# A change to a kernel

A Trainium2 kernel in raw Bass. Each change is traced through the code before it is run; then its result is given, and at the end why.

## The inputs

From the reference program:

~~~python
kernel_name = 'mk_adj_preln_d1_adj_r2_c4dc38'
_drawn_inputs = setup_inputs
def setup_inputs(seed: int=0):
    np.random.seed(seed)
    _w = jnp.asarray
    def _rec_inputs():
        import jax
        import jax.numpy as jnp
        _gk = jax.random.key(seed)
        x = 7.22e-05 + 1 * jax.random.normal(jax.random.fold_in(_gk, 1), (64, 128, 128), jnp.float32)
        _w = (1.0 + jnp.arange(128, dtype=jnp.float32)) ** (-0.5)
        _w = _w / _w.mean()
        _pij = jnp.clip(0.0625 * _w[:, None] * _w[None, :], 0.0, 1.0)
        _a = jax.random.uniform(jax.random.fold_in(_gk, 2), (64, 128, 128)) < _pij
        _af = _a.astype(jnp.float32)
        adj = _af
        _nm = jnp.ones((64, 128), dtype=bool)
        nodemask = jnp.where(_nm, 1.0, 0.0).astype(jnp.float32)
        return (x, adj, nodemask)
    x, adj, nodemask = _rec_inputs()
    def _L0_gnn_setup():
        import jax, jax.numpy as jnp
        import numpy as np
        B, N, D, C, L = (64, 256, 128, 128, 5)
        EDGE_P = 0.02
        def _gru_cell(m, h, w_ih, w_hh, b_ih, b_hh):
            gi = m @ w_ih.T + b_ih
            gh = h @ w_hh.T + b_hh
            i_r, i_z, i_n = jnp.split(gi, 3, axis=-1)
            h_r, h_z, h_n = jnp.split(gh, 3, axis=-1)
            r = jax.nn.sigmoid(i_r + h_r)
            z = jax.nn.sigmoid(i_z + h_z)
            n = jnp.tanh(i_n + r * h_n)
            return (1.0 - z) * n + z * h
        key = jax.random.key(seed)
        ks = jax.random.split(key, 8)
        x = jax.random.normal(ks[0], (B, N, D), dtype=jnp.float32)
        adj = (jax.random.uniform(ks[1], (B, N, N)) < EDGE_P).astype(jnp.float32)
        mask = jnp.ones((B, N), dtype=jnp.float32)
        s = 1.0 / np.sqrt(C).astype(np.float32)
        weight = jax.random.uniform(ks[2], (L, C, C), minval=-s, maxval=s, dtype=jnp.float32)
        w_ih = jax.random.uniform(ks[3], (3 * C, C), minval=-s, maxval=s, dtype=jnp.float32)
        w_hh = jax.random.uniform(ks[4], (3 * C, C), minval=-s, maxval=s, dtype=jnp.float32)
        b_ih = jax.random.uniform(ks[5], (3 * C,), minval=-s, maxval=s, dtype=jnp.float32)
        b_hh = jax.random.uniform(ks[6], (3 * C,), minval=-s, maxval=s, dtype=jnp.float32)
        return dict(x=x, adj=adj, mask=mask, weight=weight, w_ih=w_ih, w_hh=w_hh, b_ih=b_ih, b_hh=b_hh)
    _L0_gnn_all = _L0_gnn_setup()
    _L0_gnn_in = {k: v for k, v in _L0_gnn_all.items() if k in ('weight', 'w_ih', 'w_hh', 'b_ih', 'b_hh')}
    del _L0_gnn_all
    return {'x': x, 'adj': adj, 'nodemask': nodemask, 'L0_gnn_weight': _L0_gnn_in['weight'], 'L0_gnn_w_ih': _L0_gnn_in['w_ih'], 'L0_gnn_w_hh': _L0_gnn_in['w_hh'], 'L0_gnn_b_ih': _L0_gnn_in['b_ih'], 'L0_gnn_b_hh': _L0_gnn_in['b_hh']}
def setup_inputs(seed=0):
    import zlib
    import numpy as np
    out = dict(_drawn_inputs(seed))
    spreads = {}
    factors = {}
    for name, (base, spread) in spreads.items():
        noise = np.random.default_rng([zlib.crc32(name.encode()), seed]).standard_normal(out[name].shape)
        drawn = base * np.exp(spread * noise) if base else spread * noise
        out[name] = jnp.asarray(drawn.astype(out[name].dtype))
    for name, factor in factors.items():
        out[name] = (out[name] * factor).astype(out[name].dtype)
    return out
~~~

## The kernel

This version passes the check below.

~~~python
from contextlib import ExitStack
import concourse.bass as bass
from concourse import mybir
ALU = mybir.AluOpType
ACT = mybir.ActivationFunctionType
AX = mybir.AxisListType
F32 = mybir.dt.float32
F16 = mybir.dt.float16
I32 = mybir.dt.int32
P = 128
TG = 4
TILE = TG * P
GATES = 3
CG = GATES * P
EPS = 1e-05
ENTER = (3, 1, 1, 1, 1, 1, 1, 1, 1, 1, 4)
RING = 10
ADJ = 4
LN = 3
XSEM = 8
LEAD = 9
GAP = 4
STEPS = dict(moments=0, aggregate=1, inverse=1, shift=2, adjacency=2, ln0=3, ln1=4, high=5, turn=5, low=5, state=6, hp=6)
FOLDS = (-1, 1, 4, 9, 14)
EXPONENT = 0x7F800000
TOP = 2.0 ** 14
def gnn_kernel(nc, x, adj, maskT, fold_lhs, w_ihT, w_hhT, bias_ih, bias_hh, ident, out):
    B = x.shape[0]
    L = fold_lhs.shape[1]
    TILES = B // TG
    LAST = L - 1
    round_of = [g for g, count in enumerate(ENTER) for _ in range(count)]
    units = [(t, g - round_of[t]) for g in range(len(ENTER) + LAST) for t in range(TILES) if 0 <= g - round_of[t] < L]
    N = len(units)
    at = {u: K for K, u in enumerate(units)}
    inner = [sum(l < LAST for _, l in units[:K + 1]) for K in range(N)]
    plan = {
        0: dict.fromkeys(STEPS, -1),
        1: dict(STEPS, moments=-1, aggregate=-1, inverse=-1, shift=-1, adjacency=-1, ln0=-1, ln1=-1, high=-1, low=-1,
                turn=0, hp=0, state=0),
        2: dict(STEPS, moments=-1, aggregate=-1, inverse=-1, shift=-1, adjacency=0, ln0=0, ln1=0, high=0, low=0,
                turn=1, hp=0, state=1),
        3: dict(STEPS, moments=0, aggregate=0, inverse=0, shift=1, adjacency=1, ln0=1, ln1=2, high=2, low=2,
                turn=3, hp=3, state=3),
    }
    begin = N
    for t in reversed(range(len(plan), TILES)):
        begin = min(at[t, 0] - LEAD, begin - GAP)
        plan[t] = {step: begin + later for step, later in STEPS.items()}
    def due(step, K):
        return [t for t in range(TILES) if plan[t][step] == K]
    ends = {}
    for t in range(TILES):
        ends[t] = min(at[t, LAST] + 2, N - 1) if t < TILES - 1 else N
    ending = {K: [t for t in ends if ends[t] == K] for K in range(N + 1)}
    folding = {FOLDS[l]: l for l in range(1, L)}
    x_t = x.rearrange("(t g) n d -> t n g d", g=TG)
    adj_t = adj.rearrange("(t g) i j -> t i g j", g=TG)
    out_t = out.rearrange("(t g) n d -> t n g d", g=TG)
    with ExitStack() as ctx:
        def sb(name, shape, dt=F32):
            return ctx.enter_context(nc.sbuf_tensor(name, shape, dt))
        def bank(name):
            return ctx.enter_context(nc.psum_tensor(name, [P, TILE], F32))
        def sem(name):
            return ctx.enter_context(nc.semaphore(name))
        x_all = sb("x_all", [P, TILES, TILE])
        adj_in = sb("adj_in", [P, ADJ, TILE])
        mask_sb = sb("mask_sb", [P, B])
        ident_sb = sb("ident_sb", [P, P])
        ones = sb("ones", [P, P])
        blank = sb("blank", [P, TILE], F16)
        fold_in = sb("fold_in", [P, L * P])
        wih_sb = sb("wih_sb", [P, CG])
        whh_sb = sb("whh_sb", [P, CG])
        table_warm = sb("table_warm", [P, 1])
        u_hi = sb("u_hi", [P, CG], F16)
        u_lo = sb("u_lo", [P, CG], F16)
        v_hi = sb("v_hi", [P, L, CG], F16)
        v_lo = sb("v_lo", [P, L, CG], F16)
        b_ih = sb("b_ih", [P, GATES])
        b_hh = sb("b_hh", [P, GATES])
        b_sum = sb("b_sum", [P, GATES])
        b_hn = sb("b_hn", [P, 1])
        w_max = sb("w_max", [P, 3])
        w_bound = sb("w_bound", [P, 2])
        top = sb("top", [P, 1])
        power = sb("power", [P, 1], I32)
        unscale = sb("unscale", [P, 1])
        scale = sb("scale", [P, 1])
        bn = sb("bn", [P, 2, TG, 6])
        mean_var = sb("mean_var", [P, 2, TG, 2])
        var_eps = sb("var_eps", [P, 2, TG])
        eps = sb("eps", [P, TG])
        neg_half = sb("neg_half", [P, TG])
        rstd = sb("rstd", [P, 2, TG])
        shift = sb("shift", [P, 2, TG])
        h0 = sb("h0", [P, LN, TILE])
        a = sb("a", [P, RING, TILE], F16)
        h = sb("h", [P, RING, TILE])
        hp = ctx.enter_context(nc.sbuf_tensor("hp", [P, RING, 2 * TG, P], F16))
        nat = ctx.enter_context(nc.sbuf_tensor("nat", [P, RING, 2 * TG, P], F16))
        s_hi = sb("s_hi", [P, 2, TILE], F16)
        s_lo = sb("s_lo", [P, 2, TILE], F16)
        r = sb("r", [P, TILE])
        z = sb("z", [P, 2, TILE])
        rhn = sb("rhn", [P, TILE])
        zh = sb("zh", [P, 2, TILE])
        ps_r, ps_z, ps_hn = bank("ps_r"), bank("ps_z"), bank("ps_hn")
        ps_in = (bank("ps_in0"), bank("ps_in1"))
        ps_s, ps_t, ps_f = bank("ps_s"), bank("ps_t"), bank("ps_f")
        x_loaded = [sem(f"x_loaded{i}") for i in range(XSEM)]
        adj_loaded = [sem(f"adj_loaded{i}") for i in range(ADJ)]
        nat_loaded = [sem(f"nat_loaded{i}") for i in range(RING)]
        hp_loaded = [sem(f"hp_loaded{i}") for i in range(RING)]
        stored = sem("stored")
        whh_loaded, wih_loaded, fold_loaded = sem("whh_loaded"), sem("wih_loaded"), sem("fold_loaded")
        bias_loaded, mask_loaded, ident_loaded = sem("bias_loaded"), sem("mask_loaded"), sem("ident_loaded")
        blank_set = sem("blank_set")
        consts_set, w_max_done, bound_mm, top_done = sem("consts_set"), sem("w_max_done"), sem("bound_mm"), sem("top_done")
        w_bound_done, power_done, unscale_done, scale_done = sem("w_bound_done"), sem("power_done"), sem("unscale_done"), sem("scale_done")
        bias_done, u_hi_done, u_lo_done = sem("bias_done"), sem("u_hi_done"), sem("u_lo_done")
        v_mm, v_hi_done, v_lo_done = sem("v_mm"), sem("v_hi_done"), sem("v_lo_done")
        bn_done, aggr_done, var_done, rstd_done = sem("bn_done"), sem("aggr_done"), sem("var_done"), sem("rstd_done")
        shift_done, h0_done, a_done, t_mm = sem("shift_done"), sem("h0_done"), sem("a_done"), sem("t_mm")
        nat_hi_init, nat_lo_init = sem("nat_hi_init"), sem("nat_lo_init")
        h_hi_init, h_lo_init, h_init = sem("h_hi_init"), sem("h_lo_init"), sem("h_init")
        s_mm, r_mm, z_mm, in_mm, f_mm = sem("s_mm"), sem("r_mm"), sem("z_mm"), sem("in_mm"), sem("f_mm")
        s_hi_done, s_lo_done = sem("s_hi_done"), sem("s_lo_done")
        r_done, z_done, n_done = sem("r_done"), sem("z_done"), sem("n_done")
        rhn_done, npre_done, zn_done, h_done = sem("rhn_done"), sem("npre_done"), sem("zn_done"), sem("h_done")
        zh_done, out_done = sem("zh_done"), sem("out_done")
        h_hi_done, h_lo_done = sem("h_hi_done"), sem("h_lo_done")
        def ps_end(t):
            return ps_t if t >= TILES - ENTER[-1] and t % 2 else ps_f
        def block_of(tile_ap, q):
            return tile_ap[:, q * P:(q + 1) * P]
        def h_hi(t):
            return hp[:, t % RING, 0:TG].rearrange("p g c -> p (g c)")
        def h_lo(t):
            return hp[:, t % RING, TG:2 * TG].rearrange("p g c -> p (g c)")
        def nat_hi(t):
            return nat[:, t % RING, 0:TG].rearrange("p g c -> p (g c)")
        def nat_lo(t):
            return nat[:, t % RING, TG:2 * TG].rearrange("p g c -> p (g c)")
        def pair(buffer, t):
            return buffer[:, t % RING].rearrange("p g c -> p (g c)")
        block = ctx.enter_context(nc.Block())
        @block.sync
        def _(sp):
            def load_x(t):
                if t >= XSEM:
                    sp.wait_ge(x_loaded[t % XSEM], 16 * (t // XSEM))
                sp.dma_start(x_all[:, t].rearrange("p (g d) -> p g d", g=TG), x_t[t]).then_inc(x_loaded[t % XSEM], 16)
            def load_adj(t):
                if t >= ADJ:
                    sp.wait_ge(a_done, t - ADJ + 1)
                sp.dma_start(adj_in[:, t % ADJ].rearrange("p (g d) -> p g d", g=TG), adj_t[t]).then_inc(
                    adj_loaded[t % ADJ], 16)
            def transpose_first(t):
                sp.wait_ge(nat_lo_init, t + 1)
                if t >= RING:
                    sp.wait_ge(r_mm, at[t - RING, LAST] + 1)
                sp.dma_start_transpose(hp[:, t % RING], pair(nat, t)).then_inc(hp_loaded[t % RING], 16)
            def transpose(K):
                t = units[K][0]
                sp.wait_ge(h_lo_done, inner[K])
                sp.dma_start_transpose(nat[:, t % RING], pair(hp, t)).then_inc(nat_loaded[t % RING], 16)
            def store(t):
                sp.wait_ge(out_done, t + 1)
                sp.dma_start(out_t[t], x_all[:, t].rearrange("p (g d) -> p g d", g=TG)).then_inc(stored, 16)
            load_x(0)
            sp.dma_start(fold_in[:].rearrange("p (l d) -> p l d", l=L), fold_lhs).then_inc(fold_loaded, 16)
            load_x(1)
            load_adj(0)
            load_x(2)
            load_adj(1)
            load_x(3)
            load_adj(2)
            load_adj(3)
            for t in range(4, XSEM):
                load_x(t)
            for K in range(N + 3):
                if 1 <= K <= N and units[K - 1][1] < LAST:
                    transpose(K - 1)
                for t in due("hp", K):
                    transpose_first(t)
                for t in due("moments", K):
                    if t >= ADJ:
                        load_adj(t)
                    if t + ADJ >= XSEM and t + ADJ < TILES:
                        load_x(t + ADJ)
                if K:
                    for t in ending.get(K - 1, ()):
                        store(t)
            sp.wait_ge(stored, 16 * TILES)
        @block.tensor
        def _(pe):
            def three(ps, w_hi, w_lo, m_hi, m_lo, start, stop):
                nc.tensor.matmul(ps[:], w_hi, m_hi, start=start, stop=False)
                nc.tensor.matmul(ps[:], w_hi, m_lo, start=False, stop=False)
                return nc.tensor.matmul(ps[:], w_lo, m_hi, start=False, stop=stop)
            def h_product(K, k, ps):
                t = units[K][0]
                three(ps, block_of(u_hi, k), block_of(u_lo, k), h_hi(t), h_lo(t), True, k == 2)
            def h_products(K):
                t, l = units[K]
                if t == 0 and l == 0:
                    pe.wait_ge(h_lo_init, 1)
                elif l == 0:
                    pe.wait_ge(hp_loaded[t % RING], 16 * (t // RING + (t % RING > 0)))
                else:
                    pe.wait_ge(h_lo_done, inner[at[t, l - 1]])
                if K:
                    pe.wait_ge(r_done, K)
                h_product(K, 0, ps_r)
                if K:
                    pe.wait_ge(z_done, K)
                h_product(K, 1, ps_z)
                if K:
                    pe.wait_ge(rhn_done, K)
                h_product(K, 2, ps_hn)
            def s_product(K, k, ps):
                t, l = units[K]
                return three(ps, block_of(v_hi[:, l], k), block_of(v_lo[:, l], k),
                             s_hi[:, K % 2], s_lo[:, K % 2], k == 2, True)
            def aggregate(K):
                t, l = units[K]
                if l == 0:
                    pe.wait_ge(nat_lo_init, t + 1)
                    pe.wait_ge(a_done, t + 1)
                else:
                    pe.wait_ge(nat_loaded[t % RING], 16 * (t // RING * LAST + l))
                if K:
                    pe.wait_ge(s_lo_done, K)
                for q in range(TG):
                    a_q = block_of(a[:, t % RING], q)
                    nc.tensor.matmul(block_of(ps_s, q), block_of(nat_hi(t), q), a_q, start=True, stop=False)
                    last = nc.tensor.matmul(block_of(ps_s, q), block_of(nat_lo(t), q), a_q, start=False, stop=True)
                last.then_inc(s_mm, 1)
            def transpose_first(t):
                pe.wait_ge(h0_done, 2 * t + 2)
                if t:
                    pe.wait_ge(h_init, t)
                for q in range(TG):
                    last = nc.tensor.transpose(block_of(ps_t, q), block_of(h0[:, t % LN], q), ident_sb[:])
                last.then_inc(t_mm, 1)
            def transpose_last(t):
                pe.wait_ge(h_done, at[t, LAST] + 1)
                if t > TILES - ENTER[-1]:
                    pe.wait_ge(out_done, t - 1)
                elif t:
                    pe.wait_ge(out_done, t)
                for q in range(TG):
                    last = nc.tensor.transpose(block_of(ps_end(t), q), block_of(h[:, t % RING], q), ident_sb[:])
                last.then_inc(f_mm, 1)
            def fold(l):
                if l:
                    pe.wait_ge(v_lo_done, l)
                nc.tensor.matmul(ps_f[:, 0:CG], block_of(fold_in, l), wih_sb[:], start=True, stop=True).then_inc(v_mm, 1)
            def awake(count):
                for _ in range(count):
                    nc.tensor.matmul(ps_in[0][:], block_of(blank, 0), blank[:], start=True, stop=True)
            def first():
                pe.wait_ge(blank_set, 1)
                awake(18)
                pe.wait_ge(consts_set, 3)
                pe.wait_ge(w_bound_done, 1)
                nc.tensor.matmul(ps_s[:, 0:2], ones[:], w_bound[:], start=True, stop=True).then_inc(bound_mm, 1)
                pe.wait_ge(ident_loaded, 16)
                transpose_first(0)
                fold(0)
                awake(8)
                pe.wait_ge(top_done, 1)
                pe.wait_ge(u_lo_done, 1)
            first()
            for K in range(N):
                h_products(K)
                if K == 0:
                    aggregate(0)
                pe.wait_ge(s_lo_done, K + 1)
                if units[K][0] == 0:
                    pe.wait_ge(v_lo_done, units[K][1] + 1)
                s_product(K, 0, ps_r).then_inc(r_mm, 1)
                s_product(K, 1, ps_z).then_inc(z_mm, 1)
                for t in due("turn", K):
                    transpose_first(t)
                if K + 1 < N:
                    for t in ending[K]:
                        transpose_last(t)
                    aggregate(K + 1)
                if K >= 2:
                    pe.wait_ge(h_done, K - 1)
                s_product(K, 2, ps_in[K % 2]).then_inc(in_mm, 1)
                if K in folding:
                    fold(folding[K])
            for K in (N - 1, N):
                for t in ending[K]:
                    transpose_last(t)
        @block.scalar
        def _(act):
            def layernorm(t, half):
                act.wait_ge(shift_done, t + 1)
                if t >= LN:
                    act.wait_ge(nat_lo_init, t - LN + 1)
                    act.wait_ge(t_mm, t - LN + 1)
                for q in (2 * half, 2 * half + 1):
                    last = nc.scalar.activation(block_of(h0[:, t % LN], q), block_of(x_all[:, t], q), ACT.Relu,
                                                bias=shift[:, t % 2, q:q + 1], scale=rstd[:, t % 2, q:q + 1])
                last.then_inc(h0_done, 1)
            def natural_high(t):
                act.wait_ge(h0_done, 2 * t + 2)
                if t >= RING:
                    act.wait_ge(s_mm, at[t - RING, LAST] + 1)
                nc.scalar.activation(nat_hi(t), h0[:, t % LN], ACT.Relu).then_inc(nat_hi_init, 1)
            def transposed_high(t):
                act.wait_ge(t_mm, t + 1)
                nc.scalar.activation(h_hi(t), ps_t[:], ACT.Relu).then_inc(h_hi_init, 1)
            def transposed(t):
                act.wait_ge(t_mm, t + 1)
                if t == 0:
                    act.wait_ge(h_lo_init, 1)
                if t >= RING:
                    act.wait_ge(f_mm, t - RING + 1)
                nc.scalar.activation(h[:, t % RING], ps_t[:], ACT.Relu).then_inc(h_init, 1)
            def s_high(K):
                act.wait_ge(s_mm, K + 1)
                nc.scalar.copy(s_hi[:, K % 2], ps_s[:]).then_inc(s_hi_done, 1)
            def gate_r(K):
                act.wait_ge(r_mm, K + 1)
                if K:
                    act.wait_ge(rhn_done, K)
                nc.scalar.activation(r[:], ps_r[:], ACT.Sigmoid, bias=b_sum[:, 0:1], scale=unscale[:, 0:1]).then_inc(r_done, 1)
            def gate_z(K):
                act.wait_ge(z_mm, K + 1)
                if K >= 2:
                    act.wait_ge(h_done, K - 1)
                nc.scalar.activation(z[:, K % 2], ps_z[:], ACT.Sigmoid, bias=b_sum[:, 1:2], scale=unscale[:, 0:1]).then_inc(z_done, 1)
            def gate_n(K):
                act.wait_ge(npre_done, K + 1)
                nc.scalar.activation(ps_in[K % 2][:], ps_in[K % 2][:], ACT.Tanh, bias=b_ih[:, 2:3],
                                     scale=unscale[:, 0:1]).then_inc(n_done, 1)
            def state_high(K):
                act.wait_ge(h_done, K + 1)
                t = units[K][0]
                nc.scalar.copy(h_hi(t), h[:, t % RING]).then_inc(h_hi_done, 1)
            def v_high(l):
                act.wait_ge(v_mm, l + 1)
                nc.scalar.activation(v_hi[:, l], ps_f[:, 0:CG], ACT.Copy, scale=scale[:, 0:1]).then_inc(v_hi_done, 1)
            def first():
                act.dma_start(whh_sb[:], w_hhT).then_inc(whh_loaded, 16)
                act.dma_start(wih_sb[:], w_ihT).then_inc(wih_loaded, 16)
                act.wait_ge(consts_set, 2)
                nc.scalar.activation(table_warm[:], eps[:, 0:1], ACT.Sigmoid)
                layernorm(0, 0)
                layernorm(0, 1)
                transposed_high(0)
                act.wait_ge(whh_loaded, 16)
                act.wait_ge(scale_done, 1)
                nc.scalar.activation(u_hi[:], whh_sb[:], ACT.Copy, scale=scale[:, 0:1]).then_inc(u_hi_done, 1)
                natural_high(0)
                v_high(0)
                layernorm(1, 0)
                s_high(0)
                layernorm(1, 1)
                natural_high(1)
                transposed(0)
                act.wait_ge(bias_done, 2)
            first()
            for K in range(N):
                gate_r(K)
                gate_z(K)
                if K + 1 < N:
                    s_high(K + 1)
                if K and units[K - 1][1] < LAST:
                    state_high(K - 1)
                gate_n(K)
                for t in due("state", K):
                    transposed(t)
                for t in due("ln0", K):
                    layernorm(t, 0)
                for t in due("ln1", K):
                    layernorm(t, 1)
                for t in due("high", K):
                    natural_high(t)
                if K in folding:
                    v_high(folding[K])
        @block.vector
        def _(dve):
            def moments(t):
                dve.wait_ge(x_loaded[t % XSEM], 16 * (t // XSEM + 1))
                if t >= 2:
                    dve.wait_ge(aggr_done, t - 1)
                for q in range(TG):
                    last = nc.vector.bn_stats(bn[:, t % 2, q], block_of(x_all[:, t], q))
                last.then_inc(bn_done, 1)
            def aggregate(t):
                dve.wait_ge(bn_done, t + 1)
                if t >= 2:
                    dve.wait_ge(var_done, t - 1)
                    dve.wait_ge(shift_done, t - 1)
                for q in range(TG):
                    last = nc.vector.bn_aggr(mean_var[:, t % 2, q], bn[:, t % 2, q])
                last.then_inc(aggr_done, 1)
            def first_adjacency(t):
                dve.wait_ge(adj_loaded[t], 16)
                nc.vector.tensor_scalar(a[:, t], adj_in[:, t], 0.0, None, ALU.not_equal).then_inc(a_done, 1)
            def shift_of(t):
                dve.wait_ge(rstd_done, t + 1)
                if t >= 2:
                    dve.wait_ge(h0_done, 2 * (t - 1))
                nc.vector.scalar_tensor_tensor(out=shift[:, t % 2], in0=mean_var[:, t % 2, :, 0], scalar=-1.0,
                                               in1=rstd[:, t % 2], op0=ALU.mult, op1=ALU.mult).then_inc(shift_done, 1)
            def transposed_low(t):
                dve.wait_ge(h_hi_init, t + 1)
                nc.vector.scalar_tensor_tensor(out=h_lo(t), in0=ps_t[:], scalar=0.0, in1=h_hi(t),
                                               op0=ALU.max, op1=ALU.subtract).then_inc(h_lo_init, 1)
            def s_low(K):
                dve.wait_ge(s_hi_done, K + 1)
                nc.vector.tensor_tensor(s_lo[:, K % 2], ps_s[:], s_hi[:, K % 2], ALU.subtract).then_inc(s_lo_done, 1)
            def r_times_hn(K):
                dve.wait_ge(r_done, K + 1)
                nc.vector.scalar_tensor_tensor(out=rhn[:], in0=ps_hn[:], scalar=b_hn[:, 0:1], in1=r[:],
                                               op0=ALU.add, op1=ALU.mult).then_inc(rhn_done, 1)
            def n_input(K):
                dve.wait_ge(in_mm, K + 1)
                dve.wait_ge(rhn_done, K + 1)
                nc.vector.tensor_tensor(ps_in[K % 2][:], ps_in[K % 2][:], rhn[:], ALU.add).then_inc(npre_done, 1)
            def new_state(K):
                t = units[K][0]
                dve.wait_ge(n_done, K + 1)
                nc.vector.scalar_tensor_tensor(out=ps_in[K % 2][:], in0=z[:, K % 2], scalar=1.0, in1=ps_in[K % 2][:],
                                               op0=ALU.subtract, op1=ALU.mult).then_inc(zn_done, 1)
                dve.wait_ge(zh_done, K + 1)
                dve.wait_ge(zn_done, K + 1)
                nc.vector.tensor_tensor(h[:, t % RING], zh[:, K % 2], ps_in[K % 2][:], ALU.subtract).then_inc(h_done, 1)
            def final(t):
                if t == 0:
                    dve.wait_ge(mask_loaded, 16)
                dve.wait_ge(f_mm, t + 1)
                for q in range(TG):
                    x_q = block_of(x_all[:, t], q)
                    last = nc.vector.scalar_tensor_tensor(
                        out=x_q, in0=block_of(ps_end(t), q), scalar=mask_sb[:, t * TG + q:t * TG + q + 1],
                        in1=x_q, op0=ALU.mult, op1=ALU.add)
                last.then_inc(out_done, 1)
            def v_low(l):
                dve.wait_ge(v_hi_done, l + 1)
                nc.vector.scalar_tensor_tensor(out=v_lo[:, l], in0=ps_f[:, 0:CG], scalar=scale[:, 0:1], in1=v_hi[:, l],
                                               op0=ALU.mult, op1=ALU.subtract).then_inc(v_lo_done, 1)
            def weight_scale():
                dve.wait_ge(whh_loaded, 16)
                nc.vector.tensor_reduce(w_bound[:, 0:1], whh_sb[:], AX.X, ALU.max, apply_absolute_value=True)
                dve.wait_ge(wih_loaded, 16)
                nc.vector.tensor_reduce(w_max[:, 0:1], wih_sb[:], AX.X, ALU.max, apply_absolute_value=True)
                dve.wait_ge(fold_loaded, 16)
                nc.vector.tensor_reduce(w_max[:, 1:2], fold_in[:], AX.X, ALU.max,
                                        apply_absolute_value=True).then_inc(w_max_done, 1)
                dve.wait_ge(w_max_done, 1)
                nc.vector.tensor_tensor(w_bound[:, 1:2], w_max[:, 0:1], w_max[:, 1:2], ALU.mult).then_inc(w_bound_done, 1)
            def scale_from_bound():
                dve.wait_ge(bound_mm, 1)
                nc.vector.tensor_reduce(top[:], ps_s[:, 0:2], AX.X, ALU.max).then_inc(top_done, 1)
                dve.wait_ge(top_done, 1)
                nc.vector.tensor_scalar(power[:], top[:].bitcast(I32), EXPONENT, None, ALU.bitwise_and).then_inc(power_done, 1)
                dve.wait_ge(power_done, 1)
                nc.vector.tensor_scalar(unscale[:], power[:].bitcast(F32), 1.0 / TOP, 2.0 ** -100, ALU.mult,
                                        ALU.max).then_inc(unscale_done, 1)
                dve.wait_ge(unscale_done, 1)
                nc.vector.reciprocal(scale[:], unscale[:]).then_inc(scale_done, 1)
            def u_low():
                dve.wait_ge(u_hi_done, 1)
                nc.vector.scalar_tensor_tensor(out=u_lo[:], in0=whh_sb[:], scalar=scale[:, 0:1], in1=u_hi[:],
                                               op0=ALU.mult, op1=ALU.subtract).then_inc(u_lo_done, 1)
            def biases():
                dve.wait_ge(bias_loaded, 32)
                nc.vector.tensor_tensor(b_sum[:], b_ih[:], b_hh[:], ALU.add).then_inc(bias_done, 1)
                nc.vector.tensor_scalar(b_hn[:], b_hh[:, 2:3], scale[:, 0:1], None, ALU.mult).then_inc(bias_done, 1)
            def first():
                nc.vector.memset(blank[:], 0.0).then_inc(blank_set, 1)
                moments(0)
                aggregate(0)
                weight_scale()
                shift_of(0)
                moments(1)
                aggregate(1)
                scale_from_bound()
                transposed_low(0)
                u_low()
                shift_of(1)
                first_adjacency(0)
                dve.wait_ge(scale_done, 1)
                biases()
                v_low(0)
                moments(2)
                aggregate(2)
                s_low(0)
                first_adjacency(1)
                shift_of(2)
                dve.wait_ge(bias_done, 2)
            first()
            for K in range(N):
                r_times_hn(K)
                n_input(K)
                if K + 1 < N:
                    s_low(K + 1)
                for t in due("moments", K):
                    moments(t)
                for t in due("aggregate", K):
                    aggregate(t)
                for t in due("shift", K):
                    shift_of(t)
                for t in due("adjacency", K):
                    if t < ADJ:
                        first_adjacency(t)
                for t in ending[K]:
                    final(t)
                new_state(K)
                if K in folding:
                    v_low(folding[K])
            for K in (N,):
                for t in ending[K]:
                    final(t)
        @block.gpsimd
        def _(pool):
            def inverse_std(t):
                pool.wait_ge(aggr_done, t + 1)
                if t >= 2:
                    pool.wait_ge(shift_done, t - 1)
                    pool.wait_ge(h0_done, 2 * (t - 1))
                nc.gpsimd.tensor_tensor(var_eps[:, t % 2], mean_var[:, t % 2, :, 1], eps[:], ALU.add).then_inc(var_done, 1)
                pool.wait_ge(var_done, t + 1)
                nc.gpsimd.tensor_tensor(rstd[:, t % 2], var_eps[:, t % 2], neg_half[:], ALU.pow).then_inc(rstd_done, 1)
            def natural_low(t):
                pool.wait_ge(nat_hi_init, t + 1)
                nc.gpsimd.tensor_tensor(nat_lo(t), h0[:, t % LN], nat_hi(t), ALU.subtract).then_inc(nat_lo_init, 1)
            def adjacency(t):
                pool.wait_ge(adj_loaded[t % ADJ], 16 * (t // ADJ + 1))
                if t >= RING:
                    pool.wait_ge(s_mm, at[t - RING, LAST] + 1)
                nc.gpsimd.tensor_scalar(a[:, t % RING], adj_in[:, t % ADJ], 0.0, 0.0, ALU.is_equal, ALU.is_equal).then_inc(a_done, 1)
            def kept(K):
                t, l = units[K]
                pool.wait_ge(z_done, K + 1)
                if l == 0:
                    pool.wait_ge(h_init, t + 1)
                if K >= 2:
                    pool.wait_ge(h_done, K - 1)
                nc.gpsimd.tensor_tensor(zh[:, K % 2], z[:, K % 2], h[:, t % RING], ALU.mult).then_inc(zh_done, 1)
            def state_low(K):
                t = units[K][0]
                pool.wait_ge(h_hi_done, inner[K])
                nc.gpsimd.tensor_tensor(h_lo(t), h[:, t % RING], h_hi(t), ALU.subtract).then_inc(h_lo_done, 1)
            def first():
                nc.gpsimd.memset(eps[:], EPS).then_inc(consts_set, 1)
                nc.gpsimd.memset(neg_half[:], -0.5).then_inc(consts_set, 1)
                nc.gpsimd.memset(ones[:], 1.0).then_inc(consts_set, 1)
                pool.dma_start(ident_sb[:], ident).then_inc(ident_loaded, 16)
                pool.dma_start(b_ih[:], bias_ih).then_inc(bias_loaded, 16)
                pool.dma_start(b_hh[:], bias_hh).then_inc(bias_loaded, 16)
                pool.dma_start(mask_sb[:], maskT).then_inc(mask_loaded, 16)
                pool.wait_ge(consts_set, 2)
                inverse_std(0)
                inverse_std(1)
                natural_low(0)
                inverse_std(2)
                natural_low(1)
            first()
            for K in range(N):
                kept(K)
                for t in due("low", K):
                    if t < ADJ:
                        natural_low(t)
                if K and units[K - 1][1] < LAST:
                    state_low(K - 1)
                for t in due("inverse", K):
                    inverse_std(t)
                for t in due("adjacency", K):
                    if t >= ADJ:
                        adjacency(t)
                for t in due("low", K):
                    if t >= ADJ:
                        natural_low(t)
def kernel(x, adj, nodemask, L0_gnn_weight, L0_gnn_w_ih, L0_gnn_w_hh, L0_gnn_b_ih, L0_gnn_b_hh):
    import numpy as np
    import concourse.bacc as bacc
    from concourse.bass_utils import run_bass_kernel_spmd
    nc = bacc.Bacc("TRN2", target_bir_lowering=False, num_devices=1)
    laid_out = {
        "x": np.asarray(x),
        "adj": np.asarray(adj),
        "maskT": np.asarray(nodemask).T,
        "fold_lhs": np.asarray(L0_gnn_weight).transpose(2, 0, 1),
        "w_ihT": np.asarray(L0_gnn_w_ih).T,
        "w_hhT": np.asarray(L0_gnn_w_hh).T,
        "bias_ih": np.asarray(L0_gnn_b_ih).reshape(GATES, P).T,
        "bias_hh": np.asarray(L0_gnn_b_hh).reshape(GATES, P).T,
        "ident": np.eye(P, dtype=np.float32),
    }
    arrays, args = {}, []
    for name, a in laid_out.items():
        a = np.ascontiguousarray(a)
        arrays[f"in_{name}"] = a
        args.append(nc.dram_tensor(f"in_{name}", a.shape, mybir.dt.from_np(a.dtype), kind="ExternalInput").ap())
    out = nc.dram_tensor("out_0", np.asarray(x).shape, F32, kind="ExternalOutput").ap()
    gnn_kernel(nc, *args, out)
    r = run_bass_kernel_spmd(nc, [arrays], core_ids=[0])
    return r.results[0]["out_0"]
~~~

## The check

Each version is built for the chip and then run in the instruction-level simulator with its race detector on. The run must end, and the outputs must be finite and agree with the reference within bounds. A version can fail by a data race, a semaphore race, a deadlock, NaN or inf, wrong values, a read of memory that it has not written, or a refusal by the build. The simulator fills memory that was never written with NaN and refuses most reads of bytes that still belong to an earlier tile.

## Change 1, to the kernel above

~~~diff
--- before.py
+++ after.py
@@ -13,7 +13,7 @@
 GATES = 3
 CG = GATES * P
 EPS = 1e-05
-ENTER = (3, 1, 1, 1, 1, 1, 1, 1, 1, 1, 4)
+ENTER = (4, 1, 1, 1, 1, 1, 1, 1, 1, 1, 3)
 RING = 10
 ADJ = 4
 LN = 3
@@ -40,8 +40,8 @@
                 turn=0, hp=0, state=0),
         2: dict(STEPS, moments=-1, aggregate=-1, inverse=-1, shift=-1, adjacency=0, ln0=0, ln1=0, high=0, low=0,
                 turn=1, hp=0, state=1),
-        3: dict(STEPS, moments=0, aggregate=0, inverse=0, shift=1, adjacency=1, ln0=1, ln1=2, high=2, low=2,
-                turn=3, hp=3, state=3),
+        3: dict(STEPS, moments=0, aggregate=0, inverse=0, shift=0, adjacency=1, ln0=1, ln1=1, high=1, low=1,
+                turn=2, hp=1, state=2),
     }
     begin = N
     for t in reversed(range(len(plan), TILES)):
~~~

### Trace

1. Hunks.
- ENTER becomes (4,1,…,1,3): changes `round_of`, `units`, `at`, `inner`, `begin`, `ends` and the `out_done` waits in `transpose_last`.
- `plan[3]`: shift 1→0, ln1 2→1, high and low 2→1, turn 3→2, hp 3→1, state 3→2. Touches shift/rstd slot 1, h0 slot 0, nat/hp/h slot 3, ps_t.

2. New units. Tiles 0–3 enter round 0, tile t (4..12) round t−3, tiles 13–15 round 10.
Rounds: g0 K0–3 (tiles 0–3); g1 K4–8 (0–4); g2 K9–14 (0–5); g3 K15–21 (0–6); g4 K22–29 (0–7); g5 K30–34 (4–8); g6 35–39 (5–9); g7 40–44 (6–10); g8 45–49 (7–11); g9 50–54 (8–12); g10 55–61 (9–15); g11 62–67 (10–15); g12 68–72 (11–15); g13 73–76 (12–15); g14 77–79 (13–15). N=80.
at[t,0]: 3→3, 4→8, 5→14, 6→21, 7→29, 8→34, 9→39, 10→44, 11→49, 12→54, 13→59, 14→60, 15→61.

3. `begin = min(at[t, 0] - LEAD, begin - GAP)`: t15 52, t14 48, t13 44, t12 40, t11 36, t10 32, t9 28, t8 24, t7 20, t6 12, t5 5, t4 min(8−9, 1) = −1. In the passing code at[4,0]=12 (rounds of 3, 4, then tile 4 fifth at 7+4=11). Correction: g0 K0–2, g1 K3–6, g2 K7–11, so at[4,0]=11, at[5,0]=17, begin 2.

4. Plan of tile 4 now: moments −1, aggregate 0, inverse 0, shift 1, adjacency 1, ln0 2, ln1 3, high/turn/low 4, state/hp 5. Is `moments(4)` issued? The vector loop is `for K in range(N)` with `due("moments", K)`, and `first()` calls only `moments(0)`, `moments(1)`, `moments(2)`. It is never issued. On sync, `load_adj(t)` for t ≥ ADJ also sits under `due("moments", K)` with K from 0, so `load_adj(4)` and `load_x(8)` are never issued. x of tile 4 is loaded by `range(4, XSEM)`.

5. Vector, K=0: `r_times_hn(0)`, `n_input(0)`, `s_low(1)`, `moments(3)` brings bn_done to 4. `aggregate(3)` waits `bn_done` ≥ 4, var_done ≥ 2, shift_done ≥ 2, all met. `due("aggregate", 0)` is [3, 4], so `aggregate(4)` runs `dve.wait_ge(bn_done, t + 1)` = 5. The only increments of bn_done are in `moments`, on the same queue; the next is `moments(5)` at K=5, behind this wait. The count stays at 4 for ever.

6. Is anything met before that stall? Up to there the vector queue matches the passing code. `shift_of(3)`, moved to K=0, lies behind the stall and never issues; nor does `new_state(0)`, so h_done stays 0.

7. GpSimd, K=0: `kept(0)`, `natural_low(2)` (nat_hi_init ≥ 3, from scalar K=0), `inverse_std(3)` waits aggr_done ≥ 4, shift_done ≥ 2, h0_done ≥ 4, met; it writes var_eps and rstd slot 1 after `layernorm(1, 1)`. `inverse_std(4)` waits aggr_done ≥ 5, which never comes. The queue stops there, before `adjacency(4)`, whose `adj_loaded[0]` ≥ 32 would also go unmet.

8. Scalar. K=0: gates, `s_high(1)`, `gate_n(0)`, `layernorm(2, ·)`, `natural_high(2)`, as before. K=1: `gate_r(1)` (r_mm ≥ 2, rhn_done ≥ 1), `gate_z(1)`, then `s_high(2)` waits s_mm ≥ 3. Tensor `aggregate(2)` needs a_done ≥ 3; `first_adjacency(2)` is at vector K=0 behind the stall. Scalar stops, so the moved ln1, high and state steps of tile 3 never run.

9. Tensor. K=0 runs `transpose_first(1)`, `aggregate(1)`, `s_product` into ps_in0. K=1: `h_products(1)`, r and z products, `transpose_first(2)` (h0_done ≥ 6, h_init ≥ 2 from `transposed(1)` at scalar K=0), then `aggregate(2)` stops on a_done ≥ 3. units[0..2] are unchanged, so these instructions carry the same waits; `transpose_first(2)` writes ps_t only after h_init ≥ 2 and `fold(1)` at K=1 is not reached.

10. Sync. K=0: hp transposes of tiles 1 and 2 (nat_lo_init ≥ 2, ≥ 3). K=1: `transpose(0)` waits h_lo_done ≥ 1, from `state_low(0)` on the stopped GpSimd queue. The moved `transpose_first(3)` lies behind it.

11. Could a semaphore race be raised? With `moments(4)` absent, no increment reaches bn_done = 5 before the wait, so the wait is unsatisfied, not ambiguous. FOLDS: tile 0 layers at K=4, 9, 15, 22 need v_lo_done 2, 3, 4, 5, folds at K=1, 4, 9, 14; these precede them. Buffer sizes do not depend on ENTER, so space is unchanged.

12. Weighing. The wait `bn_done` ≥ 5 in `aggregate(4)` at vector K=0 is unmet on every schedule, since begin = −1 drops `moments(4)`. All five queues stop behind it, and no moved access of tile 3 executes first. The run should end in a deadlock.

Verdict before the run: it deadlocks (chance of passing: 2 in 100).

### Result

The version deadlocked.

~~~text
DeadlockException: Deadlock detected!
simulate(): machine quiescent with 9 timeline(s) still parked — deadlock:
  Core 0: DVE waits for an instruction of its own.
  Core 0: DVE is stuck at I-4537 (EventSemaphore, just before kernel.py:403): bn_done (Sem154) is 4 and must be >= 5. DVE I-4621 (BNStats, kernel.py:395) would add 1, but comes 52 instructions after this wait, on the same engine; 10 more instructions would add to it.
  Core 0: PE is stuck at I-415 (EventSemaphore, just before kernel.py:238): a_done (Sem160) is 2 and must be >= 3. PL I-5821 (TensorScalarPtr, kernel.py:541) would add 1, but comes 7 instructions after I-5809, where PL is stuck; 13 more instructions would add to it.
  Core 0: PL is stuck at I-5809 (EventSemaphore, just before kernel.py:531): aggr_done (Sem155) is 4 and must be >= 5. DVE I-4541 (BNStatsAggregate, kernel.py:403) would add 1, but comes 4 instructions after I-4537, where DVE is stuck; 11 more instructions would add to it.
  Core 0: ACT is stuck at I-3326 (TensorCopy, kernel.py:328): s_mm (Sem167) is 2 and must be >= 3. PE I-423 (Matmult, kernel.py:239) would add 1, but comes 8 instructions after I-415, where PE is stuck; 77 more instructions would add to it.
  Core 0: SP is stuck at I-70 (DmaTransposeAnt, kernel.py:168): h_lo_done (Sem184) is 0 and must be >= 1. PL I-5819 (TensorTensor, kernel
~~~

## Trying a fix

Steps 3 to 5 found this fault. DVE stands in `aggregate(4)` with bn_done at 4 against 5, because tile 4's begin of −1 lies outside the loop. PL's aggr_done 4 against 5 follows directly, as step 7 says. Tile 4 needs a reachable begin, K=0.

~~~diff
--- before.py
+++ after.py
@@ -46,5 +46,5 @@
     begin = N
     for t in reversed(range(len(plan), TILES)):
-        begin = min(at[t, 0] - LEAD, begin - GAP)
+        begin = max(min(at[t, 0] - LEAD, begin - GAP), 0)
         plan[t] = {step: begin + later for step, later in STEPS.items()}
     def due(step, K):
~~~

Only tile 4 moves, to begin 0: its moments and loads issue at K=0, `aggregate(4)` at K=1, hp at K=6 and its first unit at K=8. Tile 5 keeps 5. The new risk is `adjacency(4)` on GpSimd at K=2 sharing a_done with VectorE; `state_low(1)` orders it after `first_adjacency(3)`. Slots two tiles back are guarded by the existing waits. The moved steps of tile 3, never reached before, also trace without a cycle. Chance of passing: 90 in 100.

The patched version passed the check.

The run confirms the cure, for the simulator only, as the patched version was not run on a chip. With begin clamped to 0, `moments(4)`, `load_adj(4)` and `load_x(8)` are issued, and no order is added. Tile 4 gives up one unit of lead: its moments come 8 units before its first unit, against `LEAD = 9`. The new `ENTER` and `plan[3]` passed together; neither was tested alone.

## Why change 1 failed

The rule comes from the code: a tile's step is issued only if `due(step, K)` meets its plan value with K from 0, or if `first()` calls it by hand, and the vector `first()` calls only `moments(0)`, `moments(1)` and `moments(2)`. In the original kernel tile 4 started at unit 11, so its begin was 2, inside the loop.

A chip would hang as well (not run): the Trainium skill, "Debugging Trainium Hangs", names unsatisfiable semaphore waits as a cause of hangs.

The trace in hindsight. Steps 3 to 5 decided it, and steps 7 to 10 named the downstream stalls that the message prints.

One false statement: step 3, "In the passing code at[4,0]=12"; the value is 11, which the same step then gave. The result bears out steps 6 and 11: no race was reported before the deadlock. The patched version keeps the new `ENTER` and the new `plan[3]`, so the simulator found no fault in the moved steps of tile 3 once they ran.

To carry over. When a change to a schedule constant shifts computed start times, recompute each start and check that it falls inside the range of the loop that issues the step. A step that falls outside and is not issued by hand in the prologue takes its semaphore increment with it.
